# A change to a kernel

A Trainium2 kernel in raw Bass. Each change is traced through the code before it is run; then its result is given, and at the end why.

## The inputs

From the reference program:

~~~python
kernel_name = 'mk_gps_d1_gnn_r32_65b0d6'
~~~

The reference program's inputs, by name, type and shape:

~~~text
x: float32 [3125, 256]
src: int32 [53125]
dst: int32 [53125]
edge_weight: float32 [53125]
L0_gnn_W: float32 [256, 256]
L0_gnn_b: float32 [256]
L0_mix_Wqkv: float32 [768, 256]
L0_mix_ln1_g: float32 [256]
L0_mix_ln1_b: float32 [256]
L0_mix_W1: float32 [256, 256]
L0_mix_b1: float32 [256]
L0_mix_W2: float32 [256, 256]
L0_mix_b2: float32 [256]
L0_mix_ln2_g: float32 [256]
L0_mix_ln2_b: float32 [256]
L0_ffn_Wr: float32 [256, 8]
L0_ffn_br: float32 [8]
L0_ffn_W1: float32 [8, 256, 512]
L0_ffn_b1: float32 [8, 512]
L0_ffn_W2: float32 [8, 512, 256]
L0_ffn_b2: float32 [8, 256]
L0_ffn_gamma: float32 [256]
L0_ffn_beta: float32 [256]
~~~

## The kernel

This version passes the check below. Parts that the changes do not touch are left out, as marked.

~~~python
import concourse.bass as bass
from concourse import mybir
from contextlib import ExitStack, contextmanager
def gps_layer_program(nc, x, row, col, weight, gnn_wT, gnn_b, qkv_wT, ln1_g, ln1_b, mix_w1T, mix_b1,
                      mix_w2T, mix_b2, ln2_g, ln2_b, router_w, router_b, exp_w1, exp_b1, exp_w2, exp_b2,
                      ffn_g, ffn_b, out, xg_dram):
    f32, bf16, i32, u32 = mybir.dt.float32, mybir.dt.bfloat16, mybir.dt.int32, mybir.dt.uint32
    f32r = mybir.dt.float32r
    ALU, ACT, AX = mybir.AluOpType, mybir.ActivationFunctionType, mybir.AxisListType
    P = 128
    N, C = out.shape
    TILES = x.shape[0] // P
    PAIRS = TILES // 2
    LAST = N - (TILES - 1) * P
    H, HD = 8, C // 8
    HH = H // 2
    CC = C // P
    EPS_ATTN, EPS_LN = 1e-6, 1e-5
    NE, FF = exp_w1.shape[0], exp_w1.shape[2]
    FJ = FF // P
    TOPK = 2
    CAPACITY = float(-(-N * 5 // (4 * NE)))
    EK = row.shape[1]
    GC = 13
    NG = EK // GC
    LC = 64
    assert NG * GC == EK and NG % 4 == 0 and TILES + GC + (TILES * (P - 1)) // P <= LC
    HAND = 6
    HANDS = 3
    RC = HANDS * HAND
    ROUNDS = 2 * PAIRS
    COLS = -(-(EK + TILES - 1) // HAND) * HAND
    TAIL = COLS // HAND - ROUNDS * HANDS
    assert TAIL == 2 and COLS <= 512
    VE = P + HH
    NH = TOPK * FJ
    BLK = 2 * P
    UPS = 4
    NBLK = N // BLK
    EARLY = PAIRS // 2
    assert NBLK == PAIRS and NBLK % 2 == 0 and NH == 8
    ctx = ExitStack()
    with ctx:
        def sb(name, shape, dt=f32):
            return scope.enter_context(nc.sbuf_tensor(name, shape, dt))
        def sem(name):
            return ctx.enter_context(nc.semaphore(name))
        scope = ctx
        X = sb("X", [P, TILES * C])
        XN = sb("XN", [P, TILES * C])
        XS = sb("XS", [P, 2, C])
        ST = sb("ST", [P, TILES * 6])
        MV = sb("MV", [P, TILES, 2])
        SD = sb("SD", [P, TILES])
        RS = sb("RS", [P, TILES])
        NM = sb("NM", [P, TILES])
# ... lines 57 to 59 left out
        eps_ln = sb("eps_ln", [P, 1])
        ident = sb("ident", [P, P])
        iota = sb("iota", [P, P])
        iota_c = sb("iota_c", [P, COLS])
        ones = sb("ones", [P, P])
# ... lines 65 to 67 left out
        zeros = sb("zeros", [P, P])
        RW = sb("RW", [P, CC, NE])
        RB = sb("RB", [1, NE])
        mhalf = sb("mhalf", [P, 1])
        scope = ctx.enter_context(ExitStack())
# ... lines 73 to 91 left out
        SIX = sb("SIX", [P, COLS], i32)
        BID = sb("BID", [1, ROUNDS + 1, -(-RC // 4) * 4], i32)
        VX = sb("VX", [P, 2, CC, VE])
        scope = ctx.enter_context(ExitStack())
        EROW = sb("EROW", [P, EK], i32)
        ECOL = sb("ECOL", [P, EK], i32)
        EW = sb("EW", [P, EK])
# ... lines 99 to 111 left out
        scope = ctx.enter_context(ExitStack())
# ... lines 113 to 141 left out
        scope = sort_scope
        LH = sb("LH", [P, 4, GC, LC])
        AS = sb("AS", [P, 4, GC, P])
        OI = sb("OI", [P, 4, GC, P])
        LD = sb("LD", [P, GC, P])
        GSW = sb("GSW", [P, 2, P])
        GSP = sb("GSP", [P, 2, P])
        OJ = sb("OJ", [P, 2, COLS])
# ... lines 150 to 156 stand in the diff
        EXK = sb("EXK", [P, 2, C])
        KS = sb("KS", [P, 2, C])
# ... lines 159 to 169 left out
        ST2 = sb("ST2", [P, 2, 2, 6])
        MV2 = sb("MV2", [P, 2, 2, 2])
# ... lines 172 to 184 stand in the diff
        W1H = sb("W1H", [P, TOPK, CC, FF], f32r)
        W1L = sb("W1L", [P, TOPK, CC, FF], f32r)
        W2H = sb("W2H", [P, NH, C], f32r)
        W2L = sb("W2L", [P, NH, C], f32r)
        FB1 = sb("FB1", [P, TOPK, FJ])
        FB2 = sb("FB2", [P, TOPK, C])
        B2C = sb("B2C", [P, C])
# ... lines 192 to 195 left out
        ST3 = sb("ST3", [P, 2, 6])
        MV3 = sb("MV3", [P, 2, 2])
# ... lines 198 to 207 stand in the diff
        x_in = sem("x_in")
        w_in = sem("w_in")
# ... lines 210 to 237 left out
        as_ready = sem("as_ready")
# ... lines 239 to 242 left out
        oj_ready = [sem(f"oj_ready{j}") for j in range(2)]
        placed = [sem(f"placed{j}") for j in range(2)]
# ... lines 245 to 253 stand in the diff
        x_added = [sem(f"x_added{s}") for s in range(2)]
        a_xs = [sem(f"a_xs{s}") for s in range(2)]
# ... lines 256 to 281 left out
        var2 = sem("var2")
        sd2 = sem("sd2")
# ... lines 284 to 290 stand in the diff
        f_qh = sem("f_qh")
# ... lines 292 to 299 stand in the diff
        r_exp = sem("r_exp")
        topi_ready = sem("topi_ready")
        topw_ready = sem("topw_ready")
# ... lines 303 to 308 stand in the diff
        hl_ready = sem("hl_ready")
        down_done = [sem(f"down_done{s}") for s in range(2)]
        y_read = [sem(f"y_read{s}") for s in range(2)]
        w1_split = sem("w1_split")
        b2_ready = sem("b2_ready")
        res_ready = sem("res_ready")
        v3_ready = sem("v3_ready")
        rs3_ready = sem("rs3_ready")
# ... lines 317 to 340 stand in the diff
            def mark(self, ins):
                ins.then_inc(self.s, 1)
                self.n = self.n + 1
                self.local += 1
            def settle(self):
                self.eng.wait_ge(self.s, self.n)
            def link(self, ins):
                self.mark(ins)
                self.settle()
            @contextmanager
            def loop(self, trips, per, first=0):
                base = self.n
                with self.eng.Fori(first, first + trips) as i:
                    self.n, self.local = i * per + (base - first * per), 0
                    yield i
                    assert self.local == per, (self.local, per)
                self.n = base + trips * per
        @block.sync
        def _(sp):
# ... lines 360 to 368 left out
            sp.dma_start(L1G[:, :], ln1_g).then_inc(w_in, 16)
            sp.dma_start(L1B[:, :], ln1_b).then_inc(w_in, 16)
            for dst, src in ((B2R, mix_b2), (L2G, ln2_g), (L2B, ln2_b),
                             (FG, ffn_g), (FB, ffn_b), (GNB[:, :], gnn_b)):
                sp.dma_start(dst, src.to_broadcast([P, C])).then_inc(w_in, 16)
            sp.dma_start(B1C[:, :], mix_b1).then_inc(w_in, 16)
            sp.dma_start(RW[:, :, :], router_w.rearrange("(c p) o -> p c o", p=P)).then_inc(w_in, 16)
            sp.dma_start(RB[:, :], router_b).then_inc(w_in, 16)
            def store_xg(h, q, n=2):
                for s in range(n):
                    sp.wait_ge(xg_evac[s], 2 * h + (q + 1))
                sp.dma_start(xg_dram[bass.ds((4 * h + 2 * q) * P, n * P), :].rearrange("(t p) c -> p t c", p=P),
                             XGS[:, q, 0:n, :]).then_inc(xg_out[q], 16)
            with sp.Fori(0, PAIRS // 2) as h:
# ... lines 383 to 398 stand in the diff
            with sp.Fori(0, NBLK) as b:
                store_out(b, 0)
                store_out(b, 1)
            store_out(NBLK, 0, LAST)
            for s in range(2):
                sp.wait_ge(out_done[s], 16 * (NBLK + (s == 0)))
        @block.gpsimd
        def _(pool):
# ... lines 407 to 410 left out
            pool.tensor_copy(iota[:, :], iota_i[:, 0:P]).then_inc(iota_ready, 1)
# ... lines 412 to 450 left out
            with pool.Fori(0, TILES) as t:
                pool.tensor_tensor(X[:, tile(t)], X[:, tile(t)], L2B, ALU.add).then_inc(x_biased, 1)
            def columns_and_rows(i):
                for s in range(4):
                    pool.wait_ge(lh_ready, 4 * i + (s + 1))
                    if not first_of(i):
                        pool.wait_ge(grp_done, 4 * i + (s - 3))
                    pool.tensor_tensor(AS[:, s, :, LC:2 * LC], LH[:, s, :, :], per_chunk(EPC, i, s, LC), ALU.mult).then_inc(ap_ready, 1)
# ... lines 459 to 501 stand in the diff
                pool.wait_ge(v3_ready, n + 1)
# ... lines 503 to 518 stand in the diff
        def _(act):
            act.wait_ge(pool_const, 1)
            act.wait_ge(aggr_done, 1)
            act.activation(SD[:, :], MV[:, :, 1], ACT.Sqrt, bias=eps_ln[:, 0:1]).then_inc(std_ready, 1)
            act.wait_ge(rstd_ready, 1)
            def normalise(i, s):
                act.wait_ge(tp_done[s], i)
                act.wait_ge(xn_kept[s], i)
                act.activation(XS[:, s, :], X[:, tile(2 * i + s)], ACT.Identity, bias=NM[:, bass.ds(2 * i + s, 1)],
                               scale=RS[:, bass.ds(2 * i + s, 1)]).then_inc(xs_ready[s], 1)
            def xg_evacuate(h, q, s):
                act.wait_ge(g_done[s], 2 * h + (q + 1))
                act.wait_ge(xg_out[q], h * 16)
                act.copy(XGS[:, q, s, :], bank[1 + s][:, 0:C]).then_inc(xg_evac[s], 1)
# ... lines 533 to 615 left out
            def b_std(i, slots, m, var, sd):
                act.wait_ge(var, i + 1)
                act.activation(SD2[:, m, 0:len(slots)], MV2[:, m, 0:len(slots), 1], ACT.Sqrt, bias=eps_ln[:, 0:1]).then_inc(sd, 1)
            def b_normalise(i, slots):
                act.wait_ge(nm1, i + 1)
                act.wait_ge(x1tp, i)
                for s in slots:
                    act.activation(XS[:, s, :], TX[:, s, :], ACT.Identity, bias=NM2[:, s:s + 1],
                                   scale=RS2[:, 0, s:s + 1]).then_inc(x1_ready[s], 1)
            def b_hidden(i, slots):
# ... lines 626 to 630 left out
                for c in range(CC):
                    act.activation(XT[:, c, 0:len(slots), :], turned[:, :, c, :], ACT.Identity,
                                   bias=L1B[:, c:c + 1], scale=L1G[:, c:c + 1]).then_inc(x1t, 1)
# ... lines 634 to 656 left out
            b_std(PAIRS - 3, (0, 1), 1, var2, sd2)
            b_normalise(PAIRS - 1, (0, 1))
            b_hidden(PAIRS - 1, (0, 1))
            b_std(PAIRS - 2, (0, 1), 1, var2, sd2)
            b_std(PAIRS, (0,), 0, var1, sd1)
# ... lines 662 to 708 stand in the diff
            V = nc.vector
            def bcast(ap, shape):
                return ap.to_broadcast(shape)
# ... lines 712 to 723 stand in the diff
                chain.settle()
                return V.scalar_tensor_tensor(out=MV[:, lo:hi, 1], in0=nm, scalar=1.0 / C, in1=rs, op0=ALU.mult, op1=ALU.add)
            UN = 5
            assert TILES % UN == 0
            def tile_statistics(t, done):
                V.bn_stats(ST[:, bass.ds(t * 6, 6)], X[:, tile(t)]).then_inc(done, 1)
# ... lines 730 to 826 left out
            def slot_rank(g):
                at = lambda s: bass.ds((2 * g + s) * GC, GC)
                so_far = chain.n
                for s in range(2):
                    dve.wait_ge(rank_done[s], g + 1)
                    dve.wait_ge(dve_step, so_far - 1 + s)
                    V.tensor_tensor(PRD[:, s, :, :], bank[4 + s][:, 0:TILES * GC].rearrange("p (b k) -> p b k", k=GC),
                                    OH[:, :, at(s)], ALU.mult).then_inc(rank_read[s], 1)
                for s in range(2):
                    dve.wait_ge(rank_read[s], g + 1)
                    chain.mark(V.tensor_reduce(SLOT[:, at(s)], PRD[:, s, :, :].rearrange("p b k -> p k b"), AX.X, ALU.add))
            with chain.loop(NG // 2, 2) as g:
                slot_rank(g)
            chain.settle()
            chain.link(V.tensor_copy(SLOTI[:, :], SLOT[:, :]))
# ... lines 842 to 847 stand in the diff
            dve.wait_ge(lanes_ready, 1)
            def pair_operands(i, j):
                pair = (2 * j, 2 * j + 1)
                for s in pair:
                    if not first_of(i):
                        dve.wait_ge(ap_ready, 4 * i + (s - 3))
                    if not first_of(i):
                        dve.wait_ge(as_ready, 4 * i + (s - 3))
                    V.tensor_tensor(LH[:, s, :, :], per_row(LC), per_chunk(LCOL, i, s, LC), ALU.is_equal).then_inc(lh_ready, 1)
                for s in reversed(pair):
                    if not first_of(i):
                        dve.wait_ge(grp_done, 4 * i + (s - 3))
                    if s == pair[1]:
# ... lines 861 to 867 stand in the diff
            pair_operands(0, 1)
            with dve.Fori(1, NG // 4) as i:
# ... lines 870 to 875 left out
            V.tensor_scalar(SIX[:, :], SPI[:, :], 7, None, ALU.arith_shift_right).then_inc(slots_ready, 1)
            chain.settle()
            chain.link(V.tensor_copy(SLO[:, :], SLI[:, :]))
            def targets(r, cols=RC):
                _, base = nc.values_load_multi_w_load_instructions(
                    BID[0:1, bass.ds(r, 1), 0:cols].rearrange("p a c -> p (a c)"), engines=[mybir.EngineType.DVE],
                    min_val=0, max_val=(TILES - 1) * C,
                    skip_runtime_bounds_check_because="BID counts the buckets whose first column is at or before the "
# ... lines 884 to 887 left out
            def select(r, h, k):
                at = bass.ds(r * RC + (h * HAND + k), 1)
                V.tensor_scalar(SEL[:, k, :], iota[:, :], SLO[:, at], SW[:, at], ALU.is_equal, ALU.mult).then_inc(sel_ready[k % 2], 1)
            def add(base, r, h, k):
# ... lines 892 to 922 left out
            for c in range(CC):
                ins = V.tensor_tensor(KVM[:, c, :], bank[4][:, c * VE:(c + 1) * VE], hmask[:, :], ALU.mult)
# ... lines 925 to 970 left out
            def b_update(i, slots, r, h, k):
                n = len(slots)
                dve.wait_ge(sd2, i + 1)
                chain.link(V.reciprocal(RS2[:, 1, 0:n], SD2[:, 1, 0:n]))
                for s in range(2):
                    dve.wait_ge(x_added[s], nth(r, h, k + 1 - s))
                for s in slots:
                    dve.wait_ge(y_used[s], i + 1)
                    xt = X[:, tile(2 * i + s)]
                    chain.mark(V.scalar_tensor_tensor(out=xt, in0=TN[:, s, :], scalar=RS2[:, 1, s:s + 1], in1=xt,
                                                      op0=ALU.mult, op1=ALU.add))
                chain.settle()
# ... lines 983 to 1004 left out
            hand(base, ROUNDS, 0)
            b_update(PAIRS - 2, (0, 1), ROUNDS, 0, HAND)
            b_attend(PAIRS, (0,))
            b_out(PAIRS - 1, (0, 1))
# ... lines 1009 to 1089 stand in the diff
                    dve.wait_ge(gelu_done, b * NH + (n + 1))
                    V.tensor_tensor(HFL[:, par, n, 0:width], HF[:, s, 0:width], HFH[:, par, n, 0:width].bitcast(f32),
                                    ALU.subtract).then_inc(hl_ready, 1)
            def out_statistics(b, s):
                dve.wait_ge(down_done[s], b + 1)
                dve.wait_ge(res_ready, 4 * b + 2 * (s + 1))
                V.tensor_tensor(Y[:, s, :], bank[4 + s][:, 0:C], XN[:, tile(2 * b + s)], ALU.add).then_inc(y_read[s], 1)
                dve.wait_ge(y_read[s], b + 1)
                chain.mark(V.bn_stats(ST3[:, s, :], Y[:, s, :]))
                settle_for_aggr()
                chain.link(V.bn_aggr(MV3[:, s, :], ST3[:, s, :]))
                V.tensor_scalar(VE3[:, s:s + 1], MV3[:, s, 1:2], EPS_LN, None, ALU.add).then_inc(v3_ready, 1)
            def out_norm(b, s):
                chain.mark(V.scalar_tensor_tensor(out=YN[:, s, :], in0=Y[:, s, :], scalar=MV3[:, s, 0:1], in1=FG,
                                                  op0=ALU.subtract, op1=ALU.mult))
                dve.wait_ge(rs3_ready, 2 * b + (s + 1))
                dve.wait_ge(out_done[s], b * 16)
# ... lines 1107 to 1126 stand in the diff
        @block.tensor
        def _(pe):
            T = nc.tensor
            pe.wait_ge(gw_in, 16)
            pe.wait_ge(pool_const, 1)
            def transpose_tile(into, src):
                for c in range(CC):
                    ins = T.transpose(into[:, c * P:(c + 1) * P], src[:, c * P:(c + 1) * P], ident[:, :])
                return ins
# ... lines 1136 to 1165 left out
            def rank(g, s):
                G = 2 * g + s
                pe.wait_ge(rank_read[s], g)
                at = bass.ds(G * GC, GC)
# ... lines 1170 to 1311 left out
            hand(ROUNDS, 0)
            b_project(PAIRS - 1, (0, 1))
            hand(ROUNDS, 1, range(0, 2))
            b_transpose(PAIRS, (0,))
# ... lines 1316 to 1357 stand in the diff
                    ins = T.matmul(into, left, right, start=(m == 0), stop=(m == len(terms) - 1))
                return ins
            def up(b, n, width):
# ... lines 1361 to 1367 stand in the diff
            def down(b, par, u):
                if u == 0:
                    pe.wait_ge(hl_ready, b * NH + NH)
                pe.wait_ge(y_read[u], b)
# ... lines 1372 to 1390 stand in the diff
    import concourse.bacc as _bacc
# ... lines 1392 to 1421 left out
    for name, a in laid.items():
        a = _np.ascontiguousarray(a)
        arrays[f"in_{name}"] = a
        args.append(nc.dram_tensor(f"in_{name}", a.shape, _mybir.dt.from_np(a.dtype), kind="ExternalInput").ap())
    f32 = _mybir.dt.float32
    args.append(nc.dram_tensor("out_0", (n, c), f32, kind="ExternalOutput").ap())
    args.append(nc.dram_tensor("xg_rows", (tiles * 128, c), f32, kind="Internal").ap())
# ... lines 1429 to 1431 left out
~~~

## The check

Each version is built for the chip and then run in the instruction-level simulator with its race detector on. The run must end, and the outputs must be finite and agree with the reference within bounds. A version can fail by a data race, a semaphore race, a deadlock, NaN or inf, wrong values, a read of memory that it has not written, or a refusal by the build. The simulator fills memory that was never written with NaN and refuses most reads of bytes that still belong to an earlier tile.

## Change 1, to the kernel above

~~~diff
--- before.py
+++ after.py
@@ -150,7 +150,6 @@
         scope.close()
         scope = until_ffn
         QT = sb("QT", [P, CC, TILES * P])
-        IDXS = sb("IDXS", [P, HANDS, HAND], i32)
         RING = sb("RING", [P, RC, C])
         SEL = sb("SEL", [P, HAND, P])
         NK = sb("NK", [P, 2, C])
@@ -172,13 +171,15 @@
         SD2 = sb("SD2", [P, 2, 2])
         RS2 = sb("RS2", [P, 2, 2])
         HS = sb("HS", [P, CC, 2, P])
+        apart = sb("apart", [P, 400])
+        FB1A = sb("FB1A", [P, NE, FJ])
+        FW1A = sb("FW1A", [P, NE, CC, FF])
         scope.close()
         scope = ctx
         QH = sb("QH", [P, CC, TILES * P], f32r)
         QL = sb("QL", [P, CC, TILES * P], f32r)
-        MEANR = sb("MEANR", [1, C])
+        NMS = sb("NMS", [P, 1])
         MEAN = sb("MEAN", [P, CC])
-        NMS = sb("NMS", [P, 1])
         R = sb("R", [1, 12, NE])
         RI = sb("RI", [1, NE], u32)
         WB = sb("WB", [P, TOPK])
@@ -198,10 +199,7 @@
         VE3 = sb("VE3", [P, 2])
         RS3 = sb("RS3", [P, 2])
         scope = ctx.enter_context(ExitStack())
-        FW1 = sb("FW1", [P, TOPK, CC, FF])
         FW2 = sb("FW2", [P, NH, C])
-        scope.close()
-        scope = ctx
         HFH = sb("HFH", [P, 2, NH, BLK], f32r)
         HFL = sb("HFL", [P, 2, NH, BLK], f32r)
         bank = [ctx.enter_context(nc.psum_tensor(f"bank{n}", [P, 512], f32)) for n in range(8)]
@@ -245,9 +243,7 @@
         lanes_ready = sem("lanes_ready")
         table_done = sem("table_done")
         slots_ready = sem("slots_ready")
-        idx_first = sem("idx_first")
         x_biased = sem("x_biased")
-        idx_staged = [sem(f"idx_staged{h}") for h in range(HANDS)]
         gathered = [sem(f"gathered{h}") for h in range(HANDS)]
         sel_ready = [sem(f"sel_ready{s}") for s in range(2)]
         chunk_mm = [sem(f"chunk_mm{s}") for s in range(2)]
@@ -284,7 +280,7 @@
         b_done = sem("b_done")
         f_stats = sem("f_stats")
         f_var = sem("f_var")
-        f_rs = sem("f_rs")
+        f_sd = sem("f_sd")
         f_rstd = sem("f_rstd")
         f_xn = sem("f_xn")
         f_tp = sem("f_tp")
@@ -292,8 +288,6 @@
         f_ql = sem("f_ql")
         nm_summed = sem("nm_summed")
         mean_done = sem("mean_done")
-        mean_ready = sem("mean_ready")
-        mean_turned = sem("mean_turned")
         mean_col = sem("mean_col")
         logits_done = sem("logits_done")
         r_shift = sem("r_shift")
@@ -303,6 +297,8 @@
         wb_done = sem("wb_done")
         up_in = sem("up_in")
         down_in = sem("down_in")
+        b2_in = sem("b2_in")
+        fb1_ready = sem("fb1_ready")
         w2_scaled = sem("w2_scaled")
         up_done = sem("up_done")
         gelu_done = sem("gelu_done")
@@ -317,24 +313,26 @@
         yo_ready = [sem(f"yo_ready{s}") for s in range(2)]
         out_done = [sem(f"out_done{s}") for s in range(2)]
         WEIGHTS_IN = 16 * 14
-        BATCHES = ((0, 10), (10, 20), (20, TILES))
-        FBANK = (0, 1, 2, 7)
-        FDEEP = len(FBANK)
-        ROUTER_AT = (11, 13, 15)
-        LOW_BEFORE = (4, 8, 11, 14)
-        def batch_of(t):
-            return next(n for n, (lo, hi) in enumerate(BATCHES) if lo <= t < hi)
         block = ctx.enter_context(nc.Block())
         def tile(t):
             return bass.ds(t * C, C)
         def toks(t, n=P):
             return bass.ds(t * P, n)
+        BATCHES = ((0, 6), (6, 14), (14, 22), (22, TILES))
+        AHEAD = 8
+        def turned_tile(t):
+            return bank[t if t < 4 else 6 + t % 2][:, 0:C]
+        def batch_of(t):
+            return next(n for n, (lo, hi) in enumerate(BATCHES) if lo <= t < hi)
+        def with_block(b):
+            return [t for t in (AHEAD + 2 * b, AHEAD + 2 * b + 1) if t < TILES]
+        iota_ps, ew_ps = bank[4][:, 0:P], bank[5][:, 0:EK]
         def first_of(i):
             return isinstance(i, int) and i == 0
         def per_chunk(m, i, s, n):
             return m[:, bass.ds((4 * i + s) * GC, GC)].rearrange("p (k o) -> p k o", o=1).to_broadcast([P, GC, n])
         def per_row(n):
-            return iota[:, 0:n].rearrange("p (o m) -> p o m", o=1).to_broadcast([P, GC, n])
+            return iota_ps[:, 0:n].rearrange("p (o m) -> p o m", o=1).to_broadcast([P, GC, n])
         class Chain:
             def __init__(self, eng, s):
                 self.eng, self.s, self.n, self.local = eng, s, 0, 0
@@ -383,16 +381,17 @@
                 store_xg(h, 0)
                 store_xg(h, 1)
             store_xg(PAIRS // 2, 0, n=1)
+            sp.wait_ge(slots_ready, 1)
+            sp.dma_start(FB1A[:, :, :], exp_b1.rearrange("e p j -> p e j")).then_inc(up_in, 16)
+            for e in range(NE):
+                sp.wait_ge(chunk_mm[0], (e + 1) * RC)
+                sp.dma_start(FW1A[:, e, :, :], exp_w1[e, :, :].rearrange("(c p) f -> p c f", p=P)).then_inc(up_in, 16)
             sp.wait_ge(topi_ready, 1)
-            chosen = []
-            for e in range(TOPK):
-                v = sp.value_load(RI[0:1, e:e + 1], min_val=0, max_val=NE - 1)
-                sp.dma_start(FW1[:, e, :, :], exp_w1[bass.ds(v, 1), :, :].rearrange("e (c p) f -> p (e c) f", p=P)).then_inc(up_in, 16)
-                sp.dma_start(FB1[:, e, :], exp_b1[bass.ds(v, 1), :, :].rearrange("e p j -> p (e j)")).then_inc(up_in, 16)
-                chosen.append(v)
+            chosen = [sp.value_load(RI[0:1, e:e + 1], min_val=0, max_val=NE - 1) for e in range(TOPK)]
             for e, v in enumerate(chosen):
                 sp.dma_start(FW2[:, e * FJ:(e + 1) * FJ, :], exp_w2[bass.ds(v, 1), :, :].rearrange("e (j p) d -> p (e j) d", p=P)).then_inc(down_in, 16)
-                sp.dma_start(FB2[:, e, :], exp_b2[bass.ds(v, 1), :].to_broadcast([P, C])).then_inc(down_in, 16)
+            for e, v in enumerate(chosen):
+                sp.dma_start(FB2[:, e, :], exp_b2[bass.ds(v, 1), :].to_broadcast([P, C])).then_inc(b2_in, 16)
             def store_out(b, s, rows=P):
                 sp.wait_ge(yo_ready[s], b + 1)
                 sp.dma_start(out[bass.ds((2 * b + s) * P, rows), :], YO[0:rows, s, :]).then_inc(out_done[s], 16)
@@ -459,43 +458,21 @@
             columns_and_rows(0)
             with pool.Fori(1, NG // 4) as i:
                 columns_and_rows(i)
-            GATHERED = 16 * HAND
-            def stage(r, h):
-                first = isinstance(r, int) and r == 0
-                if not first:
-                    pool.wait_ge(chunk_mm[1], r * (RC // 2) - (RC // 2 - (h + 1) * (HAND // 2)))
-                    pool.wait_ge(gathered[h], r * GATHERED)
-                pool.tensor_copy(IDXS[:, h, :], SIX[:, bass.ds(r * RC + h * HAND, HAND)]
-                                 ).then_inc(idx_first if first else idx_staged[h], 1 if first else GATHERED)
-            def gather(r, h):
-                first = isinstance(r, int) and r == 0
-                if first:
-                    pool.wait_ge(idx_first, h + 1)
-                else:
-                    pool.wait_ge(slots_ready, 1)
-                    pool.wait_ge(idx_staged[h], r * GATHERED)
-                for k in range(HAND):
-                    pool.indirect_dma_start(RING[:, h * HAND + k, :], None, xg_dram,
-                                            bass.IndirectOffsetOnAxis(ap=IDXS[:, h, k:k + 1], axis=0)
-                                            ).then_inc(gathered[h], 16)
+            def gather(c):
+                r, at = divmod(c, RC)
+                k = at % HAND
+                if r:
+                    pool.wait_ge(chunk_mm[k % 2], (c - RC) // 2 + 1)
+                pool.indirect_dma_start(RING[:, at, :], None, xg_dram,
+                                        bass.IndirectOffsetOnAxis(ap=SIX[:, c:c + 1], axis=0)
+                                        ).then_inc(gathered[at // HAND], 16)
             pool.wait_ge(slots_ready, 1)
             pool.wait_ge(xg_out[0], 16 * (PAIRS // 2 + 1))
             pool.wait_ge(xg_out[1], 16 * (PAIRS // 2))
-            for h in range(HANDS):
-                stage(0, h)
-            for h in range(HANDS):
-                gather(0, h)
-            with pool.Fori(1, ROUNDS) as r:
-                for h in range(HANDS):
-                    stage(r, h)
-                    gather(r, h)
-            for h in range(TAIL):
-                stage(ROUNDS, h)
-                gather(ROUNDS, h)
-            for n, (lo, hi) in enumerate(BATCHES):
-                pool.wait_ge(f_var, n + 1)
-                pool.tensor_tensor(RS[:, lo:hi], MV[:, lo:hi, 1], mhalf[:, 0:1].to_broadcast([P, hi - lo]), ALU.pow).then_inc(f_rs, 1)
+            for c in range(COLS):
+                gather(c)
             def residuals(t):
+                pool.wait_ge(f_tp, t + 1)
                 pool.tensor_tensor(XN[:, tile(t)], XN[:, tile(t)], B2C[:, :], ALU.add).then_inc(res_ready, 1)
                 pool.tensor_tensor(X[:, tile(t)], X[:, tile(t)], FB, ALU.add).then_inc(res_ready, 1)
             def rstd3(n, s):
@@ -503,16 +480,11 @@
                 pool.tensor_tensor(RS3[:, s:s + 1], VE3[:, s:s + 1], mhalf[:, :], ALU.pow).then_inc(rs3_ready, 1)
             pool.wait_ge(b2_ready, 1)
             pool.wait_ge(mean_done, 1)
-            pool.wait_ge(f_xn, TILES)
-            pool.wait_ge(f_tp, TILES)
             residuals(0)
             residuals(1)
-            with pool.Fori(0, PAIRS - 1) as b:
-                for s in range(2):
-                    residuals(2 * b + (s + 2))
-                    rstd3(2 * b + s, s)
-            residuals(TILES - 1)
-            rstd3(TILES - 3, 0)
+            for t in range(2, TILES):
+                residuals(t)
+                rstd3(t - 2, t % 2)
             rstd3(TILES - 2, 1)
             rstd3(TILES - 1, 0)
         @block.scalar
@@ -662,47 +634,57 @@
             b_std(PAIRS - 1, (0, 1), 1, var2, sd2)
             b_normalise(PAIRS, (0,))
             b_hidden(PAIRS, (0,))
-            b_std(PAIRS, (0,), 1, var2, sd2)
-            def ffn_normalise(t):
-                act.wait_ge(f_rstd, batch_of(t) + 1)
-                act.activation(XN[:, tile(t)], X[:, tile(t)], ACT.Identity, bias=NM[:, t:t + 1],
-                               scale=RS[:, t:t + 1]).then_inc(f_xn, 1)
-            def ffn_high(t):
-                act.wait_ge(f_tp, t + 1)
-                act.copy(QH[:, :, toks(t)], bank[FBANK[t % FDEEP]][:, 0:C].rearrange("p (c n) -> p c n", n=P)
-                         ).then_inc(f_qh, 1)
+            def ffn_deviation(n):
+                lo, hi = BATCHES[n]
+                act.wait_ge(f_var, n + 1)
+                act.activation(SD[:, lo:hi], MV[:, lo:hi, 1], ACT.Sqrt, bias=eps_ln[:, 0:1]).then_inc(f_sd, 1)
+            def ffn_normalise(ts):
+                for t in ts:
+                    act.wait_ge(f_rstd, batch_of(t) + 1)
+                    act.activation(XN[:, tile(t)], X[:, tile(t)], ACT.Identity, bias=NM[:, t:t + 1],
+                                   scale=RS[:, t:t + 1]).then_inc(f_xn, 1)
+            def ffn_high(ts):
+                for t in ts:
+                    act.wait_ge(f_tp, t + 1)
+                    act.copy(QH[:, :, toks(t)], turned_tile(t).rearrange("p (c n) -> p c n", n=P)).then_inc(f_qh, 1)
             def router_exp(n, width):
                 act.wait_ge(r_shift, n + 1)
                 act.activation(R[0:1, 11, 0:width], R[0:1, 10, 0:width], ACT.Exp).then_inc(r_exp, 1)
-            for t in range(FDEEP):
-                ffn_normalise(t)
-            for t in range(TILES):
-                ffn_high(t)
-                if t + FDEEP < TILES:
-                    ffn_normalise(t + FDEEP)
-                if t in ROUTER_AT:
-                    n = ROUTER_AT.index(t)
-                    router_exp(n, (NE, NE, TOPK)[n])
-            act.wait_ge(up_in, 16 * 2 * TOPK)
-            act.wait_ge(w1_split, 1)
-            def hidden(b, par, width=BLK):
-                for n in range(NH):
+            ffn_deviation(0)
+            b_std(PAIRS, (0,), 1, var2, sd2)
+            ffn_normalise(range(0, 6))
+            ffn_deviation(1)
+            ffn_high(range(0, 4))
+            ffn_normalise(range(6, 8))
+            ffn_deviation(2)
+            ffn_normalise(range(8, 10))
+            ffn_high(range(4, 6))
+            ffn_deviation(3)
+            act.activation(R[0:1, 1, 4:5], zeros[0:1, 0:1], ACT.Exp)
+            ffn_high(range(6, 8))
+            ffn_normalise(range(10, 12))
+            router_exp(0, NE)
+            router_exp(1, NE)
+            router_exp(2, TOPK)
+            act.activation(R[0:1, 1, 5:6], zeros[0:1, 0:1], ACT.Gelu)
+            act.wait_ge(fb1_ready, 1)
+            def hidden(b, ns, width=BLK):
+                par = b % 2
+                for n in ns:
                     s = n % UPS
                     act.wait_ge(up_done, b * NH + (n + 1))
-                    if not first_of(b) or n >= UPS:
+                    if b or n >= UPS:
                         act.wait_ge(hl_ready, b * NH + (n + 1 - UPS))
-                    if n == 0 and not (isinstance(b, int) and b < 2):
+                    if n == 0 and b >= 2:
                         act.wait_ge(down_done[0], b - 1)
                         act.wait_ge(down_done[1], b - 1)
                     for into in (HF[:, s, 0:width], HFH[:, par, n, 0:width]):
                         ins = act.activation(into, bank[s][:, 0:width], ACT.Gelu, bias=FB1[:, n // FJ, n % FJ:n % FJ + 1])
                     ins.then_inc(gelu_done, 1)
-            hidden(0, 0)
-            hidden(1, 1)
-            with act.Fori(1, NBLK // 2) as j:
-                hidden(2 * j, 0)
-                hidden(2 * j + 1, 1)
-            hidden(NBLK, 0, P)
+            for b in range(NBLK + 1):
+                ffn_normalise(with_block(b))
+                hidden(b, range(NH), BLK if b < NBLK else P)
+                ffn_high(with_block(b))
         @block.vector
         def _(dve):
             chain = Chain(dve, dve_step)
@@ -712,12 +694,12 @@
             def settle_for_aggr():
                 chain.settle()
                 V.memset(carrier[0:1, 0:1], 0.0)
-            def mean_and_variance(lo=0, hi=TILES, eps=0.0):
+            def mean_and_variance(lo=0, hi=TILES):
                 st = ST[:, :].rearrange("p (t k) -> p k t", k=6)[:, :, lo:hi]
                 sd, rs, nm = SD[:, lo:hi], RS[:, lo:hi], NM[:, lo:hi]
                 chain.mark(V.tensor_tensor(sd, st[:, 1, :], st[:, 4, :], ALU.add))
                 chain.mark(V.tensor_tensor(rs, st[:, 1, :], st[:, 4, :], ALU.subtract))
-                chain.mark(V.scalar_tensor_tensor(out=nm, in0=st[:, 2, :], scalar=C * eps, in1=st[:, 5, :], op0=ALU.add, op1=ALU.add))
+                chain.mark(V.tensor_tensor(nm, st[:, 2, :], st[:, 5, :], ALU.add))
                 chain.settle()
                 chain.mark(V.tensor_scalar(MV[:, lo:hi, 0], sd, 0.5, None, ALU.mult))
                 chain.mark(V.scalar_tensor_tensor(out=rs, in0=rs, scalar=0.25, in1=rs, op0=ALU.mult, op1=ALU.mult))
@@ -842,6 +824,8 @@
             chain.mark(V.tensor_scalar(TMPI[:, :], SLOTI[:, :], 7, None, ALU.arith_shift_right))
             chain.mark(V.tensor_scalar(SLOTI[:, :], SLOTI[:, :], P - 1, None, ALU.bitwise_and))
             chain.settle()
+            chain.mark(V.tensor_copy(iota_ps, iota[:, :]))
+            chain.mark(V.tensor_copy(ew_ps, EW[:, :]))
             chain.mark(V.tensor_copy(LCOL[:, :], TMPI[:, :]))
             V.tensor_copy(LANE[:, :], SLOTI[:, :]).then_inc(lanes_ready, 1)
             chain.settle()
@@ -861,7 +845,7 @@
                         V.tensor_tensor(OI[:, s, :, :], per_row(P), per_chunk(LANE, i, s, P), ALU.is_equal).then_inc(oi_ready[s], 1)
                 for s in pair:
                     dve.wait_ge(lh_ready, 4 * i + (s + 1))
-                    V.tensor_tensor(AS[:, s, :, 0:LC], LH[:, s, :, :], per_chunk(EW, i, s, LC), ALU.mult).then_inc(as_ready, 1)
+                    V.tensor_tensor(AS[:, s, :, 0:LC], LH[:, s, :, :], per_chunk(ew_ps, i, s, LC), ALU.mult).then_inc(as_ready, 1)
                 dve.wait_ge(placed[j], i)
                 V.tensor_scalar(OJ[:, j, :], iota_c[:, :], JPAIR[:, bass.ds(2 * i + j, 1)], None, ALU.is_equal).then_inc(oj_ready[j], 1)
             pair_operands(0, 0)
@@ -1009,81 +993,96 @@
             b_x1(PAIRS, (0,))
             hand(base, ROUNDS, 1, final=True)
             b_update(PAIRS - 1, (0, 1), ROUNDS, 1, HAND)
+            def batch_statistics(lo, hi):
+                for t in range(lo, hi):
+                    tile_statistics(t, f_stats)
             def batch_variance(n):
                 lo, hi = BATCHES[n]
                 dve.wait_ge(f_stats, hi)
-                mean_and_variance(lo, hi, EPS_LN).then_inc(f_var, 1)
+                mean_and_variance(lo, hi).then_inc(f_var, 1)
             def batch_rstd(n):
                 lo, hi = BATCHES[n]
-                dve.wait_ge(f_rs, n + 1)
+                dve.wait_ge(f_sd, n + 1)
+                chain.link(V.reciprocal(RS[:, lo:hi], SD[:, lo:hi]))
                 V.scalar_tensor_tensor(out=NM[:, lo:hi], in0=MV[:, lo:hi, 0], scalar=-1.0, in1=RS[:, lo:hi],
                                        op0=ALU.mult, op1=ALU.mult).then_inc(f_rstd, 1)
-            def low_part(t):
-                dve.wait_ge(f_qh, t + 1)
-                V.tensor_tensor(QL[:, :, toks(t)], bank[FBANK[t % FDEEP]][:, 0:C].rearrange("p (c n) -> p c n", n=P),
-                                QH[:, :, toks(t)].bitcast(f32), ALU.subtract).then_inc(f_ql, 1)
-            low_done = 0
-            def low_parts(upto):
-                nonlocal low_done
-                for t in range(low_done, upto):
-                    low_part(t)
-                low_done = max(low_done, upto)
-            for t in range(*BATCHES[0]):
-                tile_statistics(t, f_stats)
+            def low_parts(ts):
+                for t in ts:
+                    dve.wait_ge(f_qh, t + 1)
+                    V.tensor_tensor(QL[:, :, toks(t)], turned_tile(t).rearrange("p (c n) -> p c n", n=P),
+                                    QH[:, :, toks(t)].bitcast(f32), ALU.subtract).then_inc(f_ql, 1)
+            batch_statistics(0, 6)
             batch_variance(0)
             b_out(PAIRS, (0,))
             batch_rstd(0)
-            for t in range(*BATCHES[1]):
-                tile_statistics(t, f_stats)
+            batch_statistics(6, 12)
+            b_update(PAIRS, (0,), ROUNDS, 1, HAND)
+            batch_statistics(12, 14)
             batch_variance(1)
-            b_update(PAIRS, (0,), ROUNDS, 1, HAND)
-            for t in range(*BATCHES[2]):
-                tile_statistics(t, f_stats)
+            batch_statistics(14, 18)
             batch_rstd(1)
+            batch_statistics(18, 22)
             batch_variance(2)
-            low_parts(2)
+            batch_statistics(22, TILES)
             batch_rstd(2)
+            batch_variance(3)
+            low_parts(range(0, 1))
+            batch_rstd(3)
             dve.wait_ge(f_rstd, len(BATCHES))
             V.tensor_reduce(NMS[:, :], NM[:, 0:TILES - 1], AX.X, ALU.add).then_inc(nm_summed, 1)
-            low_parts(LOW_BEFORE[0])
+            low_parts(range(1, 6))
             dve.wait_ge(mean_done, 1)
-            V.tensor_scalar(MEANR[:, :], bank[3][0:1, 0:C], 1.0 / N, None, ALU.mult).then_inc(mean_ready, 1)
-            dve.wait_ge(mean_turned, 1)
-            V.tensor_copy(MEAN[:, :], bank[4][:, 0:CC]).then_inc(mean_col, 1)
+            V.tensor_scalar(MEAN[:, :], bank[4][:, 0:CC], 1.0 / N, None, ALU.mult).then_inc(mean_col, 1)
             dve.wait_ge(logits_done, 1)
             chain.link(V.tensor_tensor(R[0:1, 0, :], bank[5][0:1, 0:NE], RB[:, :], ALU.add))
-            def softmax(src, dst, width, n):
-                chain.link(V.tensor_reduce(R[0:1, 1, 0:1], src, AX.X, ALU.max))
-                V.tensor_scalar(R[0:1, 10, 0:width], src, R[0:1, 1, 0:1], None, ALU.subtract).then_inc(r_shift, 1)
-                low_parts(LOW_BEFORE[n])
+            chain.link(V.tensor_reduce(R[0:1, 1, 0:1], R[0:1, 0, :], AX.X, ALU.max))
+            V.tensor_scalar(R[0:1, 10, :], R[0:1, 0, :], R[0:1, 1, 0:1], None, ALU.subtract).then_inc(r_shift, 1)
+            def over_sum(dst, width, n):
                 dve.wait_ge(r_exp, n)
                 chain.link(V.tensor_reduce(R[0:1, 1, 1:2], R[0:1, 11, 0:width], AX.X, ALU.add))
                 chain.link(V.reciprocal(R[0:1, 1, 2:3], R[0:1, 1, 1:2]))
                 return V.tensor_scalar(dst, R[0:1, 11, 0:width], R[0:1, 1, 2:3], None, ALU.mult)
-            chain.link(softmax(R[0:1, 0, :], R[0:1, 2, :], NE, 1))
+            chain.link(over_sum(R[0:1, 2, :], NE, 1))
             chain.link(V.tensor_scalar(R[0:1, 3, :], R[0:1, 2, :], float(N), 1.0, ALU.mult, ALU.max))
             chain.link(V.reciprocal(R[0:1, 4, :], R[0:1, 3, :]))
             chain.link(V.tensor_scalar(R[0:1, 5, :], R[0:1, 4, :], CAPACITY, 1.0, ALU.mult, ALU.min))
             chain.link(V.tensor_tensor(R[0:1, 6, :], R[0:1, 2, :], R[0:1, 5, :], ALU.mult))
-            chain.link(softmax(R[0:1, 6, :], R[0:1, 7, :], NE, 2))
-            chain.link(V.max(R[0:1, 8, :], R[0:1, 7, :]))
-            V.max_index(RI[0:1, :], R[0:1, 8, :], R[0:1, 7, :]).then_inc(topi_ready, 1)
-            softmax(R[0:1, 8, 0:TOPK], R[0:1, 9, 0:TOPK], TOPK, 3).then_inc(topw_ready, 1)
-            low_parts(TILES)
-            dve.wait_ge(up_in, 16 * 2 * TOPK)
-            chain.link(V.tensor_copy(W1H[:, :, :, :], FW1[:, :, :, :]))
-            V.tensor_tensor(W1L[:, :, :, :], FW1[:, :, :, :], W1H[:, :, :, :].bitcast(f32), ALU.subtract).then_inc(w1_split, 1)
-            dve.wait_ge(wb_done, 1)
-            chain.link(V.tensor_copy(WB[:, :], bank[6][:, 0:TOPK]))
-            dve.wait_ge(down_in, 16 * 2 * TOPK)
-            chain.link(V.tensor_scalar(B2C[:, :], FB2[:, 0, :], WB[:, 0:1], None, ALU.mult))
-            V.scalar_tensor_tensor(out=B2C[:, :], in0=FB2[:, 1, :], scalar=WB[:, 1:2], in1=B2C[:, :],
-                                   op0=ALU.mult, op1=ALU.add).then_inc(b2_ready, 1)
+            chain.link(V.max(R[0:1, 8, :], R[0:1, 6, :]))
+            V.max_index(RI[0:1, :], R[0:1, 8, :], R[0:1, 6, :]).then_inc(topi_ready, 1)
+            V.tensor_scalar(R[0:1, 10, :], R[0:1, 8, :], R[0:1, 8, 0:1], None, ALU.subtract).then_inc(r_shift, 1)
+            dve.wait_ge(topi_ready, 1)
+            dve.wait_ge(up_in, 16 * (NE + 1))
+            _, chosen = nc.values_load_multi_w_load_instructions(
+                RI[0:1, 0:TOPK], engines=[mybir.EngineType.DVE], min_val=0, max_val=NE - 1,
+                skip_runtime_bounds_check_because="RI holds places of the NE experts that max_index found")
+            w1 = lambda e: FW1A[:, bass.ds(chosen[e], 1), :, :].rearrange("p e c f -> p (e c f)")
+            flat1 = lambda m, e: m[:, e, :, :].rearrange("p c f -> p (c f)")
+            def low_w1(e):
+                return V.tensor_tensor(flat1(W1L, e), w1(e), flat1(W1H, e).bitcast(f32), ALU.subtract)
+            chain.mark(V.tensor_copy(flat1(W1H, 0), w1(0)))
+            chain.link(over_sum(R[0:1, 7, :], NE, 2))
+            V.tensor_scalar(R[0:1, 10, 0:TOPK], R[0:1, 7, 0:TOPK], R[0:1, 7, 0:1], None, ALU.subtract).then_inc(r_shift, 1)
+            low_w1(0).then_inc(w1_split, 1)
             for e in range(TOPK):
-                chain.mark(V.tensor_scalar(FW2[:, e * FJ:(e + 1) * FJ, :], FW2[:, e * FJ:(e + 1) * FJ, :], WB[:, e:e + 1], None, ALU.mult))
-            chain.settle()
-            chain.link(V.tensor_copy(W2H[:, :, :], FW2[:, :, :]))
-            V.tensor_tensor(W2L[:, :, :], FW2[:, :, :], W2H[:, :, :].bitcast(f32), ALU.subtract).then_inc(w2_scaled, 1)
+                ins = V.tensor_copy(FB1[:, e, :], FB1A[:, bass.ds(chosen[e], 1), :].rearrange("p e j -> p (e j)"))
+            ins.then_inc(fb1_ready, 1)
+            over_sum(R[0:1, 9, 0:TOPK], TOPK, 3).then_inc(topw_ready, 1)
+            chain.link(V.tensor_copy(flat1(W1H, 1), w1(1)))
+            low_w1(1).then_inc(w1_split, 1)
+            def scale_w2():
+                dve.wait_ge(wb_done, 1)
+                chain.link(V.tensor_copy(WB[:, :], bank[5][:, 0:TOPK]))
+                dve.wait_ge(down_in, 16 * TOPK)
+                for e in range(TOPK):
+                    chain.mark(V.tensor_scalar(FW2[:, e * FJ:(e + 1) * FJ, :], FW2[:, e * FJ:(e + 1) * FJ, :], WB[:, e:e + 1], None, ALU.mult))
+                chain.settle()
+                chain.link(V.tensor_copy(W2H[:, :, :], FW2[:, :, :]))
+                V.tensor_tensor(W2L[:, :, :], FW2[:, :, :], W2H[:, :, :].bitcast(f32), ALU.subtract).then_inc(w2_scaled, 1)
+            def mix_b2():
+                dve.wait_ge(b2_in, 16 * TOPK)
+                chain.link(V.tensor_scalar(B2C[:, :], FB2[:, 0, :], WB[:, 0:1], None, ALU.mult))
+                V.scalar_tensor_tensor(out=B2C[:, :], in0=FB2[:, 1, :], scalar=WB[:, 1:2], in1=B2C[:, :],
+                                       op0=ALU.mult, op1=ALU.add).then_inc(b2_ready, 1)
             def split_hidden(b, par, ns, width=BLK):
                 for n in ns:
                     s = n % UPS
@@ -1107,20 +1106,29 @@
                 chain.settle()
                 V.scalar_tensor_tensor(out=YO[:, s, :], in0=YN[:, s, :], scalar=RS3[:, s:s + 1], in1=X[:, tile(2 * b + s)],
                                        op0=ALU.mult, op1=ALU.add).then_inc(yo_ready[s], 1)
-            def out_step(b, par, before=True, width=BLK):
-                split_hidden(b + 1, par, range(0, 4), width)
-                if before:
-                    out_norm(b - 1, 1)
+            def out_step(b, width=BLK):
+                nxt = (b + 1) % 2
+                split_hidden(b + 1, nxt, range(0, 4), width)
+                out_norm(b - 1, 1)
                 out_statistics(b, 0)
-                split_hidden(b + 1, par, range(4, 8), width)
+                low_parts(with_block(b + 1))
+                split_hidden(b + 1, nxt, range(4, 8), width)
                 out_norm(b, 0)
                 out_statistics(b, 1)
-            split_hidden(0, 0, range(NH))
-            out_step(0, 1, before=False)
-            with chain.loop(NBLK // 2 - 1, 12) as j:
-                out_step(2 * j + 1, 0)
-                out_step(2 * j + 2, 1)
-            out_step(NBLK - 1, 0, width=P)
+            split_hidden(0, 0, range(0, 4))
+            low_parts(range(6, AHEAD))
+            split_hidden(0, 0, range(4, 8))
+            scale_w2()
+            low_parts(with_block(0))
+            split_hidden(1, 1, range(0, 4))
+            mix_b2()
+            split_hidden(1, 1, range(4, 8))
+            low_parts(with_block(1))
+            out_statistics(0, 0)
+            out_norm(0, 0)
+            out_statistics(0, 1)
+            for b in range(1, NBLK):
+                out_step(b, BLK if b + 1 < NBLK else P)
             out_norm(NBLK - 1, 1)
             out_statistics(NBLK, 0)
             out_norm(NBLK, 0)
@@ -1316,42 +1324,35 @@
             hand(ROUNDS, 1, range(2, 6))
             b_hidden(PAIRS, (0,))
             b_project(PAIRS, (0,))
-            def ffn_transpose(t):
-                pe.wait_ge(f_xn, t + 1)
-                if t >= FDEEP:
-                    pe.wait_ge(f_ql, t - FDEEP + 1)
-                transpose_tile(bank[FBANK[t % FDEEP]], XN[:, tile(t)]).then_inc(f_tp, 1)
+            def ffn_transpose(ts):
+                for t in ts:
+                    pe.wait_ge(f_xn, t + 1)
+                    if t >= 6:
+                        pe.wait_ge(f_ql, t - 1)
+                    transpose_tile(turned_tile(t), XN[:, tile(t)]).then_inc(f_tp, 1)
             def scaled_sum(n):
                 lo, hi = BATCHES[n]
                 pe.wait_ge(f_rstd, n + 1)
                 for t in range(lo, hi):
                     rows = P if t < TILES - 1 else LAST
-                    T.matmul(bank[3][0:1, 0:C], RS[0:rows, t:t + 1], X[0:rows, tile(t)], start=(t == 0), stop=False)
+                    for c in range(CC):
+                        T.matmul(bank[4][:, c:c + 1], X[0:rows, bass.ds(t * C + c * P, P)], RS[0:rows, t:t + 1],
+                                 start=False, stop=False, skip_group_check=True)
+            T.matmul(bank[4][:, 0:CC], zeros[:, :], iota_c[:, 0:CC], start=True, stop=False)
             scaled_sum(0)
-            for t in range(4):
-                ffn_transpose(t)
+            ffn_transpose(range(0, 4))
             scaled_sum(1)
+            ffn_transpose(range(4, 6))
             scaled_sum(2)
+            scaled_sum(3)
+            T.matmul(bank[4][:, 0:CC], ones[0:LAST, :], NM[0:LAST, TILES - 1:TILES].to_broadcast([LAST, CC]), start=False, stop=False, skip_group_check=True)
             pe.wait_ge(nm_summed, 1)
-            T.matmul(bank[3][0:1, 0:C], NMS[:, :], ones[:, 0:1].to_broadcast([P, C]), start=False, stop=False)
-            ins = T.matmul(bank[3][0:1, 0:C], NM[0:LAST, TILES - 1:TILES], ones[0:LAST, 0:1].to_broadcast([LAST, C]), start=False, stop=True)
-            ins.then_inc(mean_done, 1)
-            for t in range(4, 8):
-                ffn_transpose(t)
-            pe.wait_ge(mean_ready, 1)
-            for c in range(CC):
-                ins = T.matmul(bank[4][:, c:c + 1], MEANR[0:1, c * P:(c + 1) * P], ones[0:1, 0:1], start=True, stop=True)
-            ins.then_inc(mean_turned, 1)
+            T.matmul(bank[4][:, 0:CC], ones[:, :], NMS[:, 0:1].to_broadcast([P, CC]), start=False, stop=True).then_inc(mean_done, 1)
+            ffn_transpose(range(6, 8))
             pe.wait_ge(mean_col, 1)
             for c in range(CC):
                 ins = T.matmul(bank[5][0:1, 0:NE], MEAN[:, c:c + 1], RW[:, c, :], start=(c == 0), stop=(c == CC - 1))
             ins.then_inc(logits_done, 1)
-            for t in range(8, TILES):
-                ffn_transpose(t)
-            pe.wait_ge(topw_ready, 1)
-            T.matmul(bank[6][:, 0:TOPK], ones[0:1, :], R[0:1, 9, 0:TOPK], start=True, stop=True).then_inc(wb_done, 1)
-            pe.wait_ge(w1_split, 1)
-            pe.wait_ge(f_ql, TILES)
             def products(into, pairs):
                 terms = [term for lh, ll, rh, rl in pairs for term in ((ll, rh), (lh, rl), (lh, rh))]
                 for m, (left, right) in enumerate(terms):
@@ -1361,7 +1362,9 @@
                 s = n % UPS
                 e, j = divmod(n, FJ)
                 f, at = slice(j * P, (j + 1) * P), bass.ds(b * BLK, width)
-                if not first_of(b) or n >= UPS:
+                if n == 0:
+                    pe.wait_ge(f_ql, min(2 * b + 2, TILES) if b else 4)
+                if b or n >= UPS:
                     pe.wait_ge(gelu_done, b * NH + (n + 1 - UPS))
                 products(bank[s][:, 0:width], [(W1H[:, e, c, f], W1L[:, e, c, f], QH[:, c, at], QL[:, c, at])
                                                    for c in range(CC)]).then_inc(up_done, 1)
@@ -1372,19 +1375,26 @@
                 rows = slice(u * P, (u + 1) * P)
                 products(bank[4 + u][:, 0:C], [(HFH[:, par, n, rows], HFL[:, par, n, rows], W2H[:, n, :], W2L[:, n, :])
                                                for n in range(NH)]).then_inc(down_done[u], 1)
-            def block_step(b, par, width=BLK):
+            def ups(b, ns):
+                for n in ns:
+                    up(b, n, BLK if b < NBLK else P)
+            pe.wait_ge(w1_split, 1)
+            ups(0, range(0, FJ))
+            pe.wait_ge(topw_ready, 1)
+            T.matmul(bank[5][:, 0:TOPK], ones[0:1, :], R[0:1, 9, 0:TOPK], start=True, stop=True).then_inc(wb_done, 1)
+            pe.wait_ge(w1_split, TOPK)
+            ups(0, range(FJ, NH))
+            ffn_transpose(with_block(0))
+            ups(1, range(NH))
+            ffn_transpose(with_block(1))
+            pe.wait_ge(w2_scaled, 1)
+            down(0, 0, 0)
+            down(0, 0, 1)
+            for b in range(1, NBLK):
                 for u in range(2):
-                    for n in range(u * NH // 2, (u + 1) * NH // 2):
-                        up(b + 1, n, width)
-                    down(b, par, u)
-            for n in range(NH):
-                up(0, n, BLK)
-            pe.wait_ge(w2_scaled, 1)
-            with pe.Fori(0, NBLK // 2 - 1) as j:
-                block_step(2 * j, 0)
-                block_step(2 * j + 1, 1)
-            block_step(NBLK - 2, 0)
-            block_step(NBLK - 1, 1, P)
+                    ups(b + 1, range(u * NH // 2, (u + 1) * NH // 2))
+                    down(b, b % 2, u)
+                ffn_transpose(with_block(b + 1))
             down(NBLK, 0, 0)
 def kernel(**inputs):
     import numpy as _np
~~~

### Trace

1. Hunks, in order.
- Buffers: `IDXS` and `MEANR` go. `apart`, `FB1A` and `FW1A` join the scope that closes before `QH`. `FW1` goes. `FW2` no longer shares bytes with `HFH`/`HFL`.
- Semaphores: idx_first, idx_staged, f_rs, mean_ready and mean_turned go. f_sd, b2_in and fb1_ready come.
- Helpers: `BATCHES` becomes four ranges, `turned_tile` uses banks 0-3 and then 6/7, and `iota_ps`/`ew_ps` sit in banks 4/5.
- SP: loads all NE experts' first weights early, with split semaphores.
- Pool: unrolled gathers straight from `SIX`; residuals per tile.
- ACT: Sqrt in place of pow, a new order, and late tiles interleaved with blocks.
- DVE: `iota_ps`/`ew_ps` copies, new batches, sorted softmax, dynamic expert slices, `scale_w2`, `mix_b2`, unrolled output.
- PE: column-wise mean in bank 4, transposes spread over blocks.

2. Shapes. `UN` = 5 divides TILES, and `BATCHES` needs TILES > 22. TILES = 25 gives PAIRS = 12 and ROUNDS = 24, so the rounds use 432 columns and the tail 12: COLS = 444. EK = 416 gives 416 + 24 = 440, rounded up to 444, which agrees. EK fits a 512-column bank. C = 256 and NE = 8 are printed in the input list.

3. Does a gather overwrite a live ring slot? For c = 18: r = 1, at = 0, k = 0, and the wait is `chunk_mm[0]` >= 1, the use of column 0. For c = 19 the wait is `chunk_mm[1]` >= 1. For c = 443 it is `chunk_mm[1]` >= 425//2 + 1 = 213, exactly column 425. RC and HAND are even, so parity matches. `gathered[h]` is shared by six DMAs. The next round's first increment needs a chunk done on that hand, which follows PE's full-count wait if that unprinted wait is unchanged. `SIX` is complete at `slots_ready`.

4. Prefetch: the largest `chunk_mm[0]` wait is 8*18 = 144, below 222. `up_in` is awaited only at its full total of 16*9, as are `down_in` and `b2_in` at 32, so no partial count misleads.

5. `iota_ps` and `ew_ps`: both are written by DVE with `chain.mark`, and the `chain.settle()` after `LANE` covers them before `pair_operands`. Each reading tensor_tensor has one PSUM and one SBUF operand, within the one-PSUM-input limit that the Trainium skill's PSUM page gives. Pool's `per_chunk(EPC...)` stays outside PSUM. Whether PE places into bank 4 or 5 meanwhile is in left-out lines.

6. Mean. `T.matmul(bank[4][:, 0:CC], zeros, iota_c, start=True)` writes zeros and sets the bits of both columns. The rest add with start=False, so no group clears another. Each tile adds X^T times its RS column. `NMS` covers 24 full tiles and the NM column of tile 24 covers LAST rows; multiplying by ones puts the sums on every channel. The value is right. The opening matmul has no wait, and the last `hand` on DVE may still be reading its banks. Which banks those are is not printed, so this stays open.

7. Deviation order. ACT `ffn_deviation(0)` needs f_var 1, then `b_std` serves `b_out(PAIRS)`. DVE `batch_rstd(0)` needs f_sd 1, already given. `b_update(PAIRS)` changes tile 24 and settles before statistics of 22-24. f_sd 2, 3 and 4 each come before the ACT waits that depend on their rstd. Removing eps from the variance is matched by `bias=eps_ln`.

8. First transposes. Tiles 0-5 use banks 0-3, 6, 7. Tile 6 waits f_ql >= 5 (tile 4 read) and tile 7 waits f_ql >= 6. DVE gives 6 before waiting on mean_done, and ACT gives `ffn_high` up to tile 5 first. No cycle.

9. Router. `V.max` sorts R6 into R8. Exp of R8 - R8[0] over its sum gives the sorted softmax, so its first two are the earlier top two; max_index on R6 gives the same experts. R10 and R11 are rewritten only after r_exp or a linked read. The dummy Exp and Gelu write R[1,4] and R[1,5], bytes apart from the 0..2 used. With NE = 8 they are inside the row.

10. Expert weights. RI is loaded after `wait_ge(topi_ready, 1)`. W1H expert 0 is marked, and the links in `over_sum` settle it before `low_w1(0)`. PE waits w1_split 1 for n = 0..3 and TOPK for the rest. FB1's two copies sit on the strict FIFO DVE queue and the second increments. WB in bank 5 follows topw_ready, after DVE's logits read.

11. Does ACT normalise tiles twice? The prologue does 0..11, then `with_block(0)` is 8, 9 and `with_block(1)` is 10, 11 again. f_xn therefore runs ahead: after the second pass over tile 8 it is 13, which meets tile 12's wait early. Is tile 12 transposed too soon? PE transposes 12 after `up(2, 7)`, which waits gelu_done >= 20. ACT reaches hidden(2) only after normalising 12, 13. Is tile 8 rewritten under PE? Its transpose follows `up(0, 7)`, waiting gelu_done 4, after the repeat. Tiles 10, 11 follow gelu_done 12 likewise. Tile 24 belongs to b = 8, ordered by gelu_done 68. Values repeat identically, and Pool's residual waits f_tp, later still. The overshoot is harmless.

12. Block tail for deadlock. Tiles 8, 9 need f_ql 7, 8; DVE does 6, 7 between the two halves of `split_hidden(0)`. Then `low_parts` 8, 9 needs f_qh, after ACT hidden(0), whose last hl wait is 4. For b = 1, DVE waits f_qh 13 after splitting block 2's first four; ACT n = 7 needs hl_ready 20, exactly those. PE's down(1,1,1) needs y_read[1] = 1 from block 0. It closes. For b = 12, up waits f_ql 25, and tile 24 is done at b = 7 of DVE.

13. Reuse of banks and HFH. up(0,0) waits f_ql 4, freeing banks 0-3. Hidden b = 2 waits down_done 1. Down 0 in bank 4 follows w2_scaled, after the MEAN read; bank 5 follows the WB read.

14. Does FW1A survive until read? It is allocated in the closed scope, so later ctx buffers lie over it. FW2 and FB2 are loaded from topi_ready on, and ACT writes HF and HFH n = 0..3 after w1_split 1, while DVE still reads expert 1 from FW1A. No printed semaphore separates them. `apart` (1600 bytes) shifts FW1A, but the scope total depends on left-out lines and cannot be formed. The first writes by DVE to HFL come after its own last read of FW1A only in program order. QH writes are early and would matter only if FW1A lay low; some 100 KB of earlier buffers in that scope argues against it.

15. Weighing. All printed counts, orders and values close, including the duplicate normalise. The riskiest access is the dynamic read of FW1A for expert 1 against FW2 and HFH; no printed semaphore closes it. The unwaited bank 4 matmul is next. Either would show as a data race. With no fault established, the forecast is a pass.

Verdict before the run: it passes the check (chance of passing: 72 in 100).

### Result

The version passed the check. It also gave the right result on a Trainium2 chip.

## Why change 1 passed

A near version failed with a data race:

~~~text
PsumBankConflict: PSUM bank conflict (core 0): PE WRITE(bank0) and the earlier Activation READ(bank0) both use PSUM bank 0, partitions 0-31, and nothing orders them: the earlier instruction is Activation instruction #690 and engine PE is only synchronized with Activation instructions through #689.
Prior Instruction I-2915 : ACT TensorCopy wait:S[f_tp]>=1 out=[dt.float32r@QH_set:[[6400, 128], [3200, 2], [1, 128]]] in=[dt.float32@bank0_set:[[512, 128], [1, 256]]]  update:S[f_qh]++1
[cut]
~~~

From that version to this one (the hunks that bear on the fault; 7 others are left out):

~~~diff
--- before.py
+++ after.py
@@ -320,10 +320,7 @@
             return bass.ds(t * P, n)
         BATCHES = ((0, 6), (6, 14), (14, 22), (22, TILES))
-        FT_SLOTS = [bank[n][:, 0:C] for n in range(4)] + [bank[n][:, C:2 * C] for n in range(4)] + \
-                   [bank[n][:, m * C:(m + 1) * C] for n in (6, 7) for m in range(2)]
-        AHEAD = len(FT_SLOTS)
-        FT_RING = 4
+        AHEAD = 8
         def turned_tile(t):
-            return FT_SLOTS[t] if t < AHEAD else FT_SLOTS[AHEAD - FT_RING + (t - AHEAD) % FT_RING]
+            return bank[t if t < 4 else 6 + t % 2][:, 0:C]
         def batch_of(t):
             return next(n for n, (lo, hi) in enumerate(BATCHES) if lo <= t < hi)
@@ -1335,6 +1328,6 @@
                 for t in ts:
                     pe.wait_ge(f_xn, t + 1)
-                    if t >= AHEAD:
-                        pe.wait_ge(f_ql, t - FT_RING + 1)
+                    if t >= 6:
+                        pe.wait_ge(f_ql, t - 1)
                     transpose_tile(turned_tile(t), XN[:, tile(t)]).then_inc(f_tp, 1)
             def scaled_sum(n):
~~~

The easiest place to break was a PE transpose entering a bank whose earlier tile ACT or DVE still reads. `return bank[t if t < 4 else 6 + t % 2][:, 0:C]` gives tiles 0-5 the banks 0, 1, 2, 3, 6, 7. From tile 6, `pe.wait_ge(f_ql, t - 1)` requires the low part of tile t-2, the bank's previous user. DVE computes that only after `dve.wait_ge(f_qh, t + 1)`, so both readers are finished. Banks 0-3 pass to `up(0, 0)` after f_ql 4.

The near version put tiles 4-7 in `bank[n][:, C:2 * C]` of banks 0-3 and waited only from `if t >= AHEAD`, with AHEAD = 12. Its message names ACT's copy of tile 0 from bank 0 (f_tp>=1). The PE write is likely the transpose of tile 4. If the near version calls its helpers in the order of the passing one, PE had passed `scaled_sum(1)`, whose f_rstd 2 depends on `ffn_deviation(1)`, likely #689; the next ACT instruction is tile 0's copy, #690. Disjoint columns do not help. The message applies the rule per bank and partitions; the PSUM skill page states it per bank and quadrant, reads included. The chip run of the passing version was correct; the near version on a chip is not run.

The trace in hindsight. The forecast was right. Steps 8 and 13 decided it: six separate banks, f_ql 5 and 6 for tiles 6 and 7, f_ql 4 before `up(0, 0)`. They never asked what a shared bank with disjoint columns would do.
Step 7 is false in "then `b_std` serves `b_out(PAIRS)`": it increments sd2, and the printed wait on sd2 is in `b_update`.
Recounted and correct: 213 in step 3, f_xn 13 and gelu_done 4, 12, 68 in step 11, hl_ready 20 in step 12.
Step 6's bank 4 doubt and step 14's placement doubt rested on left-out lines; step 14's "some 100 KB" is an estimate. The check found no race at either in this build. The chip result was right, which does not by itself prove an order there.

To carry over. When a change re-maps PE outputs over PSUM banks, list for each bank the previous tile's ACT and DVE readers and find the PE wait that covers both; different columns of one bank do not replace that wait.
